# A change to a kernel

A Trainium2 kernel in raw Bass. Each change is traced through the code before it is run; then its result is given, and at the end why.

## The inputs

From the reference program:

~~~python
kernel_name = 'mk_xattn_ffn_d4_seqx_r8_c1eb67'
~~~

The reference program's inputs, by name, type and shape:

~~~text
x: float32 [4, 256, 256]
ctx_2048: float32 [4, 1601, 256]
pos_BxS2: int32 [4, 1601]
itok_BxS_4096_4607: int32 [4, 256]
L0_xattn_W_qkv: float32 [768, 256]
L0_xattn_W_o: float32 [256, 256]
L0_xattn_beta_q: float32 []
L0_xattn_beta_k: float32 []
L0_xattn_gate: float32 []
L0_xattn_log_tau: float32 []
L0_ffn_W1: float32 [8, 256, 512]
L0_ffn_b1: float32 [8, 512]
L0_ffn_W2: float32 [8, 512, 512]
L0_ffn_b2: float32 [8, 512]
L0_ffn_W3: float32 [8, 512, 256]
L0_ffn_b3: float32 [8, 256]
L0_ffn_Wg: float32 [256, 8]
L0_ffn_bg: float32 [8]
L1_xattn_Wq: float32 [2048, 256]
L1_xattn_Wk: float32 [512, 256]
L1_xattn_Wv: float32 [512, 256]
L1_xattn_Wo: float32 [256, 2048]
L1_xattn_q_norm_w: float32 [128]
L1_xattn_k_norm_w: float32 [128]
L1_ffn_weight: float32 [256, 256]
L1_ffn_scale_weight: float32 [256]
L1_ffn_bias: float32 [256]
L2_xattn_q_w: float32 [256, 256]
L2_xattn_q_b: float32 [256]
L2_xattn_k_w: float32 [256, 256]
L2_xattn_k_b: float32 [256]
L2_xattn_v_w: float32 [256, 256]
L2_xattn_v_b: float32 [256]
L2_xattn_k_img_w: float32 [256, 256]
L2_xattn_k_img_b: float32 [256]
L2_xattn_v_img_w: float32 [256, 256]
L2_xattn_v_img_b: float32 [256]
L2_xattn_o_w: float32 [256, 256]
L2_xattn_o_b: float32 [256]
L2_xattn_norm_q_w: float32 [256]
L2_xattn_norm_k_w: float32 [256]
L2_xattn_norm_k_img_w: float32 [256]
L2_ffn_Wg: float32 [256, 8]
L2_ffn_W1: float32 [8, 256, 352]
L2_ffn_W3: float32 [8, 256, 352]
L2_ffn_W2: float32 [8, 352, 256]
L2_ffn_sw1: float32 [256, 352]
L2_ffn_sw3: float32 [256, 352]
L2_ffn_sw2: float32 [352, 256]
L3_xattn_Wq: float32 [256, 2048]
L3_xattn_Wk: float32 [256, 512]
L3_xattn_Wv: float32 [256, 512]
L3_xattn_Wo: float32 [2048, 256]
L3_xattn_q_norm_w: float32 [128]
L3_xattn_k_norm_w: float32 [128]
L3_ffn_w_gate: float32 [256, 8]
L3_ffn_w_gate_up: float32 [8, 256, 256]
L3_ffn_w_down: float32 [8, 128, 256]
L3_ffn_w_sh_gate_up: float32 [256, 1024]
L3_ffn_w_sh_down: float32 [512, 256]
~~~

## The kernel

This version passes the check below. Parts that the changes do not touch are left out, as marked.

~~~python
import itertools
from contextlib import ExitStack
import concourse.bass as bass
import numpy as np
from concourse import mybir
from concourse.alu_op_type import AluOpType as ALU
F32 = mybir.dt.float32
F32R = mybir.dt.float32r
I32 = mybir.dt.int32
U32 = mybir.dt.uint32
ACT = mybir.ActivationFunctionType
AX = mybir.AxisListType
P = 128
B, S, D = 4, 256, 256
CTX = 1601
# ... lines 16 to 19 left out
CTILES = -(-CTX // P)
# ... lines 21 to 104 left out
def memory_attention(nc, m, w):
# ... lines 106 to 112 left out
    TURN = [(c, t0, min(t0 + 4, CTILES)) for t0 in range(0, CTILES, 4) for c in range(DC)]
# ... lines 114 to 120 left out
    with Stage(nc, "a0") as st:
# ... lines 122 to 125 left out
        rows = [st.sb(f"rows{i}", [P, CTILES, D]) for i in range(3)]
# ... lines 127 to 145 left out
        item_ready, item_hi, item_rest, item_free, s_ready, raw_ok, neg_ok, exp_ok, mask_ok = [
            st.sem(n) for n in "item_ready item_hi item_rest item_free s_ready raw_ok neg_ok exp_ok mask_ok".split()]
# ... lines 148 to 151 left out
        def number(b, task):
# ... lines 153 to 157 left out
        def parts(task):
            kind, k = task
            if kind == "CX":
                c, t0, t1 = TURN[k]
# ... lines 162 to 171 left out
        def load_first(sp):
# ... lines 173 to 177 left out
            sp.dma_start(rows[0][0:CLAST, CTILES - 1, :], w["ctx"][0, FULL:CTX, :]).then_inc(rows_in[0], 16)
# ... lines 179 to 185 left out
        with nc.Block(name="a0_all") as block:
            @block.sync
            def _(sp):
# ... lines 189 to 195 left out
                def store(b):
                    sp.wait_ge(item_free, number(b, ("CX", NT - 1)) + 1)
# ... lines 198 to 203 left out
                sp.dma_start(m.z_slots.rearrange("(p r) d -> p r d", p=P),
                             m.zero[:, :, :].to_broadcast([P, SLOTS // P, D])).then_inc(m.filled, 16)
# ... lines 206 to 210 left out
            def _(pe):
                def turn(b, task):
                    kind, k = task
                    i = number(b, task)
                    if i >= ring(i):
                        pe.wait_ge(item_free, i - ring(i) + 1)
                    out = bank(i)
                    if kind == "CX":
                        c, t0, t1 = TURN[k]
# ... lines 220 to 223 left out
                        else:
                            pe.wait_ge(first_rows[t0 // 4], 16)
# ... lines 226 to 237 left out
                    else:
                        pe.wait_ge(w_lo, 1)
                        pe.wait_ge(item_free, number(b, ("NX", 0)) + 1)
# ... lines 241 to 247 left out
                def rest(b, task):
# ... lines 249 to 252 left out
                    if width % 2:
                        c, t0, _t1 = TURN[task[1]]
# ... lines 255 to 272 left out
                def scores(b, q):
# ... lines 274 to 277 left out
                    for k, (a, e) in enumerate(CH):
                        n = 0
                        if q == 0:
                            pe.wait_ge(item_free, max(number(b, ("Q", DC - 1)), number(b, ("CX", DC * (k + 1) - 1))) + 1)
# ... lines 282 to 361 left out
            def _(act):
# ... lines 363 to 369 left out
                def low(b, task):
# ... lines 371 to 373 left out
                    act.activation(lo, bank(i)[:, 0:width], ACT.Copy).then_inc(item_free, 1)
# ... lines 375 to 452 left out
            def _(dve):
# ... lines 454 to 462 left out
                def normalise(b):
                    dve.wait_ge(rstd_ok, b + 1)
                    if b:
                        dve.wait_ge(item_ready, number(b - 1, ("NX", 0)) + 1)
                    for q in range(QT):
                        dve.tensor_scalar(z[:, q, :], m.x[:, QT * b + q, :], mv[:, q, 0:1], rstd[:, 1, q:q + 1],
                                          ALU.subtract, ALU.mult).then_inc(z_ok, 1)
# ... lines 470 to 539 left out
                def first_low(task):
# ... lines 541 to 543 left out
                    dve.tensor_tensor(lo, bank(i)[:, 0:width], hi.bitcast(F32), ALU.subtract).then_inc(item_free, 1)
# ... lines 545 to 596 left out
HD = 128
KVH, REP = 4, 4
# ... lines 599 to 624 left out
GROUPS = B * KVH
# ... lines 626 to 630 left out
def wanted(kind, g, i):
# ... lines 632 to 635 left out
    if kind in NEXT_BATCH:
        late = kind == "RS" or kind == "RA" and i >= 3
        return g % KVH == (KVH - 1 if late else KVH - 2) and g + KVH < GROUPS
    if kind in ("MX", "NB"):
# ... lines 640 to 642 left out
    if kind in ("OX", "Y"):
# ... lines 644 to 647 left out
def plan_groups(rope):
    turns = []
    for g in range(GROUPS + 1):
        for names in GROUP_TURNS[rope]:
            turns.append([task for task in (task_of(name, g) for name in names.split()) if wanted(*task)])
    return turns
def plan_first(rope):
    tasks = [task_of(name, KVH - 1) for name in FIRST_TASKS[rope].split()]
    return [[("W", KVH - 2, i) if kind == "V" else (kind, g, i) for kind, g, i in tasks]]
def grouped_attention(nc, m, name, w, rope):
    tiles = [(t * P, P if t < CTILES - 1 else CLAST, None) for t in range(CTILES)]
    if rope:
        tiles += [(CTX + q * P, P, q) for q in range(QT)]
    KT = len(tiles)
    NK = CTX + (S if rope else 0)
    GQ = REP * S
    NJ = GQ // P
    NG = 2
    JG = NJ // NG
    T = KT * NG
    UNITS = GROUPS * NG
# ... lines 669 to 673 left out
    KB = [(t0, min(t0 + 4, KT)) for t0 in range(0, KT, 4)]
    KEND = [t[0] for t in tiles] + [NK]
    SCALE = HD ** -0.5
    half = HD // 2
    with Stage(nc, name) as st:
# ... lines 679 to 684 left out
        qw = st.sb("qw", [P, HD])
        kw = st.sb("kw", [P, HD])
        WIDTHS = (DC * 2 * HD, DC * REP * HD, REP * D)
        wf = st.sb("wf", [P, max(WIDTHS)])
        wr = [[st.sb(f"wr{k}{i}", [P, n], F32R) for i in range(2)] for k, n in enumerate(WIDTHS)]
        k_rows = st.sb("k_rows", [P, KT, HD])
        v_rows = [st.sb(f"v_rows{i}", [P, KT, VW]) for i in range(2)]
        q_rows = st.sb("q_rows", [P, QT, REP, HD])
        k_sq = st.sb("k_sq", [P, 2, KT])
        k_rstd = st.sb("k_rstd", [P, 2, KT])
        q_sq = st.sb("q_sq", [P, 3, QT * REP])
        square = st.sb("square", [P, 6, HD])
# ... lines 697 to 703 left out
        o_rows = st.sb("o_rows", [P, NJ, HD])
        ot = [st.sb(f"ot{i}", [P, NJ * P], F32R) for i in range(2)]
        if rope:
            y_in = st.sb("y_in", [P, QT, D])
            cs = st.sb("cs", [P, 2, KT, half])
# ... lines 709 to 714 left out
            by_cos = st.sb("by_cos", [P, 4 * HD])
            by_sin = st.sb("by_sin", [P, 4 * HD])
        norm_in, zeroed = st.sem("norm_in"), st.sem("zeroed")
        ct_in = [st.sem(f"ct_in{i}") for i in range(2)]
        pos_in, rows_ok, angles, tab_ok = [st.sem(n) for n in "pos_in rows_ok angles tab_ok".split()]
        (pre0, pre1, pre2, w_hi, w_lo, dstep, pstep, var_ok, nrstd_ok, z_ok,
         item_ready, item_act, item_free, k_normed, q_scaled, k_ready, q_normed, spread_ok, negb_ok,
         st_ready, kept, peaked, shifted, exp_done, pv_done, o_done) = [st.sem(n) for n in (
             "pre0 pre1 pre2 w_hi w_lo dstep pstep var_ok nrstd_ok z_ok "
             "item_ready item_act item_free k_normed q_scaled k_ready q_normed spread_ok negb_ok "
             "st_ready kept peaked shifted exp_done pv_done o_done").split()]
        shifted_dve = st.sem("shifted_dve")
        pre = (pre0, pre1, pre2)
        end_turned, end_hi, end_lo, end_ready, end_done = [
            st.sem(n) for n in "end_turned end_hi end_lo end_ready end_done".split()]
        def peaks(n):
# ... lines 731 to 737 stand in the diff
            return ring[:, n % RING, :]
        def run(label, turns, attend):
            flat = [task for turn in turns for task in turn]
            items = [t for t in flat if t[0] in ("PX", "NX", "KV", "Q", "KX", "QX", "OX", "Y", "MX")]
            number = {task: i for i, task in enumerate(items)}
            acted = {task: i + 1 for i, task in enumerate(t for t in items if t[0] not in ("PX", "Y", "MX"))}
            weights = [t for t in flat if t[0] == "W"]
            splits = {task: i + 1 for i, task in enumerate(weights)}
            normed_k = {task: i + 1 for i, task in enumerate(t for t in flat if t[0] == "KN")}
            rotated_k = {task: i + 1 for i, task in enumerate(t for t in flat if t[0] == "KR" and t[2] % 2)}
            normed_q = {task: i + 1 for i, task in enumerate(t for t in flat if t[0] == "QN")}
            squared = [t for t in flat if t[0] == "KV"]
            norms = {(t[1] + 1 if attend else t[1]): t for t in flat if t[0] == "NX"}
            def turn_of_batch(g):
                return g // KVH + 1 if attend else 1
            def tokens_of(g):
                b = g // KVH + 1 if attend else 0
                return m.x[:, b * QT:(b + 1) * QT, :]
            ITEM_BANKS = (2, 3) if attend else (2, 3, 6, 7)
            ZEROED = 4 + (1 if rope else 0)
            NORMS = 3 if rope else 2
# ... lines 759 to 762 left out
            def bank(task):
                return ITEM_BANKS[number[task] % len(ITEM_BANKS)]
# ... lines 765 to 768 left out
            def staged(g, k):
                if attend:
# ... lines 771 to 773 left out
            def turned_keys(g, k, i):
                a0, e0 = KEND[KB[k][0]], KEND[KB[k][1]]
                return kt[i][:, a0:e0], e0 - a0
            with nc.Block(name=label) as block:
                @block.sync
                def _(sp):
                    def load_positions(b):
                        full = (CTILES - 1) * P
                        sp.dma_start(pos_i[0:CTILES - 1, :], w["pos"][b:b + 1, 0:full]
                                     .rearrange("a (t p) -> (a t) p", p=P)).then_inc(pos_in, 16)
                        sp.dma_start(pos_i[CTILES - 1:CTILES, 0:CLAST],
                                     w["pos"][b:b + 1, full:CTX]).then_inc(pos_in, 16)
                        sp.dma_start(pos_i[CTILES:KT, :], w["tok"][b:b + 1, :]
# ... lines 787 to 793 left out
                    def load_weights(g, k):
                        sp.dma_start(staged(g, k), (w["wkv"], w["wq"], w["wo"])[k][(g + 2) % KVH if k < 2 else g % KVH])\
                            .then_inc(pre[k], 16)
                    if not attend:
                        load_weights(KVH - 2, 0)
                        sp.dma_start(qw[:, :], w["qw"].partition_broadcast(P)).then_inc(norm_in, 16)
                        sp.dma_start(kw[:, :], w["kw"].partition_broadcast(P)).then_inc(norm_in, 16)
                        if rope:
# ... lines 802 to 805 left out
                        load_weights(KVH - 2, 1)
                        load_context(0, 1)
                        for k in (0, 1):
                            sp.wait_ge(w_lo, splits[("W", KVH - 2, k)])
                            load_weights(KVH - 1, k)
# ... lines 811 to 818 left out
                    def KV(g, t):
                        if g % KVH == KVH - 2 and t in (3, CTILES - 1) and g + KVH < GROUPS:
                            sp.wait_ge(item_ready, number[("KV", g, t)] + 1)
                            load_context(g // KVH + 1, 0 if t == 3 else 1)
                    def PR(g, _i):
                        b = g // KVH + 2
# ... lines 825 to 828 left out
                    if rope:
                        load_positions(1)
                    does = {"W": W, "KV": KV, "PR": PR}
# ... lines 832 to 836 left out
                def _(pe):
                    def begin(task):
                        i = number[task]
                        if i >= len(ITEM_BANKS):
                            pe.wait_ge(item_free, i - len(ITEM_BANKS) + 1)
                        return m.ps[:, bank(task), :]
                    def PX(g, _i):
                        out = begin(("PX", g, 0))
                        pe.wait_ge(rows_ok, turn_of_batch(g))
                        pe.transpose(out[:, 0:KT], pos_rows[:, :], m.ident[0:KT, 0:KT]).then_inc(item_ready, 1)
                    def NX(g, i):
                        pe.wait_ge(z_ok, QT * turn_of_batch(g))
# ... lines 849 to 854 left out
                    def KV(g, t):
# ... lines 856 to 860 left out
                        if t in (0, 4) and g % KVH == KVH - 1:
                            pe.wait_ge(ct_in[t // 4], 32 * turn_of_batch(g))
# ... lines 863 to 871 left out
                    def Q(g, q):
# ... lines 873 to 875 left out
                        if g in norms and q == 0:
                            pe.wait_ge(item_free, number[norms[g]] + 1)
# ... lines 878 to 885 left out
                    def KX(g, k):
                        out = begin(("KX", g, k))
                        t0, t1 = KB[k]
                        if rope:
                            pe.wait_ge(k_ready, rotated_k[("KR", g, 2 * k + 1)])
                        else:
                            pe.wait_ge(item_free, number[("KV", g, t1 - 1)] + 1)
# ... lines 893 to 897 left out
                    def QX(g, k):
                        out = begin(("QX", g, k))
                        pe.wait_ge(q_normed, normed_q[("QN", g, QT - 1)])
# ... lines 901 to 905 left out
                    def OX(g, k):
# ... lines 907 to 911 left out
                    def Y(g, q):
# ... lines 913 to 915 left out
                        pe.wait_ge(item_free, number[("OX", g, 1)] + 1)
# ... lines 917 to 925 left out
                    def MX(g, i):
# ... lines 927 to 931 left out
                    def NB(g, i):
                        u = unit_of(g, i)
                        pe.wait_ge(item_free, number[("MX", g, i)] + 1)
# ... lines 935 to 942 left out
                    def scores(n):
# ... lines 944 to 951 left out
                        if g and G == 0 and t % 4 == 0:
                            pe.wait_ge(item_free, number[("KX", g - 1, t // 4)] + 1)
                        if g and t == 0:
                            pe.wait_ge(item_free, number[("QX", g - 1, G)] + 1)
# ... lines 956 to 972 left out
                    def end_turn(k):
                        if k == 0:
                            pe.wait_ge(item_free, len(items))
                        pe.wait_ge(o_done, UNITS - NG + k + 1)
# ... lines 977 to 994 left out
                    does = {"PX": PX, "NX": NX, "KV": KV, "Q": Q, "KX": KX, "QX": QX, "OX": OX, "Y": Y, "MX": MX, "NB": NB}
# ... lines 996 to 1015 left out
                def _(act):
                    def W(g, k):
                        if loaded(g, k):
                            act.wait_ge(pre[k], 16 * loaded(g, k))
                        if k == 2 and ("Y", g, 1) in number:
                            act.wait_ge(item_ready, number[("Y", g, 1)] + 1)
                        act.activation(wr[k][0][:, :], staged(g, k), ACT.Copy).then_inc(w_hi, 1)
                    def begin(task):
                        act.wait_ge(item_ready, number[task] + 1)
# ... lines 1025 to 1027 left out
                    def KV(g, t):
# ... lines 1029 to 1033 left out
                        act.activation(square[0:r, i % 2, :], src[0:r, 0:HD], ACT.Square,
                                       accum_out=k_sq[0:r, 0, t:t + 1])
                        if attend and g:
                            act.wait_ge(pv_done, KT * (NG * g - 1) + t + 1)
                        act.activation(v_rows[(g + 1) % 2][0:r, t, 0:HD], src[0:r, HD:2 * HD], ACT.Copy)\
                           .then_inc(item_act, 1)
                    def Q(g, q):
# ... lines 1041 to 1045 left out
                        for h in range(REP):
                            i = q * REP + h
                            ins = act.activation(square[:, 2 + h, :], src[:, h * HD:(h + 1) * HD],
                                                 ACT.Square, accum_out=q_sq[:, 0, i:i + 1])
                        ins.then_inc(item_act, 1)
                    def KX(g, k):
                        hi, n = turned_keys(g, k, 0)
                        act.activation(hi, begin(("KX", g, k))[:, 0:n], ACT.Copy).then_inc(item_act, 1)
                    def QX(g, k):
                        act.activation(qt[0][:, k * 512:(k + 1) * 512], begin(("QX", g, k)), ACT.Copy)\
                           .then_inc(item_act, 1)
                    def OX(g, k):
                        act.activation(ot[0][:, k * 512:(k + 1) * 512], begin(("OX", g, k)), ACT.Copy)\
                           .then_inc(item_act, 1)
                    def keep(n):
# ... lines 1061 to 1063 left out
                        if g and G == 0 and t % 4 == 0:
                            act.wait_ge(k_normed, normed_k[("KN", g - 1, t // 4)])
# ... lines 1066 to 1080 left out
                    def RS(g, _i):
                        for i in range(2):
                            act.wait_ge(angles, 2 * (turn_of_batch(g) - 1) + i + 1)
                            act.activation(cs[:, i, :, :], cs[:, i, :, :], ACT.Sin).then_inc(tab_ok, 1)
# ... lines 1085 to 1087 left out
                    if not attend:
                        act.wait_ge(zeroed, ZEROED)
                    does = {"RS": RS, "W": W, "NX": NX, "KV": KV, "Q": Q, "KX": KX, "QX": QX, "OX": OX, "NB": NB}
                    for n, turn in enumerate(turns):
                        if attend and 0 <= n - EXP_LAG < TURNS:
                            exp(n - EXP_LAG)
                        if attend and n < TURNS:
                            keep(n)
                        for task, g, i in turn:
                            if task in does:
                                does[task](g, i)
                        if attend and n == END_AT:
                            end_high(0)
                    if attend:
                        end_high(1)
                @block.gpsimd
                def _(pool):
                    step = Step(pool, pstep)
                    def N(g, _i):
                        pool.wait_ge(var_ok, turn_of_batch(g))
                        pool.tensor_tensor(rstd[:, 1, :], rstd[:, 0, :], m.nhalf[:, 0:1].to_broadcast([P, QT]),
                                           ALU.pow).then_inc(nrstd_ok, 1)
                    def KN(g, c):
                        t0, t1 = KB[c]
                        pool.wait_ge(item_act, acted[("KV", g, t1 - 1)])
                        step(pool.tensor_scalar(k_sq[:, 1, t0:t1], k_sq[:, 0, t0:t1], 1.0 / HD, 1e-6, ALU.mult, ALU.add))
                        pool.tensor_tensor(k_rstd[:, (g + 1) % 2, t0:t1], k_sq[:, 1, t0:t1],
                                           m.nhalf[:, 0:1].to_broadcast([P, t1 - t0]), ALU.pow).then_inc(k_normed, 1)
                    def QN(g, q):
                        if q == 0:
                            pool.wait_ge(item_act, acted[("Q", g, QT - 1)])
                            step(pool.tensor_scalar(q_sq[:, 1, :], q_sq[:, 0, :], 1.0 / HD, 1e-6, ALU.mult, ALU.add))
                            step(pool.tensor_tensor(q_sq[:, 2, :], q_sq[:, 1, :],
                                                    m.nhalf[:, 0:1].to_broadcast([P, QT * REP]), ALU.pow))
                            step(pool.tensor_scalar(q_sq[:, 2, :], q_sq[:, 2, :], SCALE, None, ALU.mult))
                            pool.wait_ge(item_free, number[("Q", g, QT - 1)] + 1)
# ... lines 1124 to 1129 stand in the diff
                        if t == 0:
                            pool.wait_ge(negb_ok, u + 1)
                        pool.wait_ge(kept, n + 1)
                        pool.tensor_tensor(slot(n)[0:r, :], slot(n)[0:r, :], negb[0:r, u % 2, :], ALU.add)\
                            .then_inc(shifted, 1)
                    def GP(g, j):
                        k, t = PAIRS[j]
                        if j >= 4:
                            pool.wait_ge(m.added, j - 3)
                        pool.indirect_dma_start(out=got(j), out_offset=None, in_=m.y_slots,
                                                in_offset=bass.IndirectOffsetOnAxis(ap=m.slot[:, k, t:t + 1], axis=0))\
                            .then_inc(m.fetched[j % 4], 16)
                    if not attend:
                        if rope:
                            pool.memset(pos_i[:, :], 0).then_inc(zeroed, 1)
                        for i in range(2):
# ... lines 1146 to 1152 stand in the diff
                            shift(s)
                        for task, g, i in turn:
                            if task in does:
                                does[task](g, i)
                    if attend:
                        token_powers(pool, m, "f1" if rope else "f3", EARLY)
                @block.vector
                def _(dve):
                    step = Step(dve, dstep)
                    def W(g, k):
                        dve.wait_ge(w_hi, splits[("W", g, k)])
                        dve.tensor_tensor(wr[k][1][:, :], staged(g, k), wr[k][0][:, :].bitcast(F32),
                                          ALU.subtract).then_inc(w_lo, 1)
                    def begin(task):
                        if task in acted:
                            dve.wait_ge(item_act, acted[task])
                        else:
                            dve.wait_ge(item_ready, number[task] + 1)
                        return m.ps[:, bank(task), :]
                    def low(task, dst, hi, width):
                        src = begin(task)
                        dve.tensor_tensor(dst, src[:, 0:width], hi.bitcast(F32), ALU.subtract)\
                           .then_inc(item_free, 1)
# ... lines 1176 to 1182 left out
                    def N(g, _i):
                        if rope:
                            dve.wait_ge(m.added, 2 * TT if attend else 2 * QT)
                        for q in range(QT):
                            ins = dve.bn_stats(stats[:, q, :], tokens_of(g)[:, q, :])
                        step(ins)
                        for q in range(QT):
                            ins = dve.bn_aggr(mv[:, q, :], stats[:, q, :])
                        step(ins)
                        dve.tensor_scalar(rstd[:, 0, :], mv[:, :, 1], 1e-5, None, ALU.add).then_inc(var_ok, 1)
                    def NX(g, i):
                        low(("NX", g, i), flat2(zt[1][:, :, :]), flat2(zt[0][:, :, :]), 512)
                    def KV(g, t):
                        r = tiles[t][1]
                        src = begin(("KV", g, t))
                        dve.tensor_tensor(k_rows[0:r, t, :], src[0:r, 0:HD], kw[0:r, :], ALU.mult)\
                           .then_inc(item_free, 1)
                    def Q(g, q):
                        src = begin(("Q", g, q))
# ... lines 1202 to 1242 stand in the diff
                    def QX(g, k):
                        low(("QX", g, k), qt[1][:, k * 512:(k + 1) * 512], qt[0][:, k * 512:(k + 1) * 512], 512)
                    def OX(g, k):
                        low(("OX", g, k), ot[1][:, k * 512:(k + 1) * 512], ot[0][:, k * 512:(k + 1) * 512], 512)
                    def Y(g, q):
                        src = begin(("Y", g, q))
                        x = m.x[:, (g - 1) // KVH * QT + q, :]
                        dve.tensor_tensor(x, x, src[:, 0:D], ALU.add).then_inc(item_free, 1)
                    def highest(n):
                        u, t = divmod(n, KT)
                        r = tiles[t][1]
                        dve.wait_ge(kept, n + 1)
                        if t > 1:
                            dve.wait_ge(peaked, peaks(n - 1))
# ... lines 1257 to 1260 left out
                    def MX(g, i):
                        src = begin(("MX", g, i)).rearrange("p (j n) -> p j n", j=JG)
                        dve.tensor_reduce(negmax[:, unit_of(g, i) % 2, :].unsqueeze(2), src, AX.X, ALU.max, negate=True)\
                           .then_inc(item_free, 1)
# ... lines 1265 to 1271 left out
                    def outputs(u):
                        dve.wait_ge(pv_done, KT * (u + 1))
                        G = u % NG
                        o = m.ps[:, 6:8, :].rearrange("p b (i n) -> p (b i) n", i=2)
                        step(dve.reciprocal(rsum[:, :].unsqueeze(2), o[:, :, HD:VW]))
                        dve.tensor_tensor(o_rows[:, G * JG:(G + 1) * JG, :], o[:, :, 0:HD],
                                          rsum[:, :].unsqueeze(2).to_broadcast([P, JG, HD]), ALU.mult)\
                           .then_inc(o_done, 1)
                    def NZ(g, _i):
                        dve.wait_ge(nrstd_ok, turn_of_batch(g))
                        for q in range(QT):
                            dve.tensor_scalar(z[:, q, :], tokens_of(g)[:, q, :], mv[:, q, 0:1], rstd[:, 1, q:q + 1],
                                              ALU.subtract, ALU.mult).then_inc(z_ok, 1)
                    def PR(g, _i):
                        dve.wait_ge(pos_in, 48 * turn_of_batch(g))
                        dve.tensor_copy(pos_rows[:, :], pos_i[:, :]).then_inc(rows_ok, 1)
                    def PX(g, _i):
# ... lines 1289 to 1295 stand in the diff
                        magic = 12582912.0
                        PI = 3.1415925
                        cos, sin = cs[:, 0, :, :], cs[:, 1, :, :]
                        if i == 0:
                            step(dve.tensor_tensor(ang, pos_f[:, :].unsqueeze(2).to_broadcast([P, KT, half]),
                                                   invf[:, :].unsqueeze(1).to_broadcast([P, KT, half]), ALU.mult))
                        if i == 1:
                            step(dve.tensor_scalar(tmp, ang, 1.0 / (2 * np.pi), magic, ALU.mult, ALU.add))
                        if i == 2:
                            step(dve.tensor_scalar(tmp, tmp, -magic, None, ALU.add))
                        if i in (3, 4, 5):
                            step(dve.scalar_tensor_tensor(out=sin, in0=tmp, scalar=-(c1, c2, c3)[i - 3],
                                                          in1=ang if i == 3 else sin, op0=ALU.mult, op1=ALU.add))
                        if i == 6:
                            step(dve.tensor_scalar(cos, sin, np.pi / 2, None, ALU.add))
                        if i == 7:
                            step(dve.tensor_scalar(tmp, cos, np.pi, -2 * np.pi, ALU.is_gt, ALU.mult))
                        if i == 8:
                            step(dve.tensor_tensor(cos, cos, tmp, ALU.add))
                        if i == 9:
                            dve.tensor_scalar(cos, cos, PI, -PI, ALU.min, ALU.max).then_inc(angles, 1)
                            dve.tensor_scalar(sin, sin, PI, -PI, ALU.min, ALU.max).then_inc(angles, 1)
                    def end_low(k):
                        dve.wait_ge(end_hi, k + 1)
                        dve.tensor_tensor(ot[1][:, k * 512:(k + 1) * 512], m.ps[:, 2 + k, :],
                                          ot[0][:, k * 512:(k + 1) * 512].bitcast(F32), ALU.subtract).then_inc(end_lo, 1)
                    if not attend:
# ... lines 1323 to 1329 stand in the diff
                            outputs(v // KT - 1)
                        if attend and n < TURNS and n % KT:
                            highest(n)
                        if attend and 0 <= s < TURNS and by_turn[s]:
                            shift(s)
                        for task, g, i in turn:
                            if task in does:
                                does[task](g, i)
                        if attend and n == END_AT:
                            end_low(0)
                            token_statistics(dve, m, step, EARLY)
                    if attend:
                        outputs(UNITS - 1)
                        end_low(1)
                        for q in range(QT):
# ... lines 1345 to 1348 left out
        run(f"{name}_first", plan_first(rope), False)
        run(f"{name}_groups", plan_groups(rope), True)
# ... lines 1351 to 1371 left out
def gelu_experts(nc, m, w):
    H = 512
    HC = H // P
    NB, BS = SLOT_BLOCKS, SLOT_BLOCK
# ... lines 1376 to 1383 left out
    with Stage(nc, "f0") as st:
# ... lines 1385 to 1396 left out
        sums = [st.sb(f"sums{i}", [P, s + TT, NE]) for i, s in enumerate((1, 2, 4))]
# ... lines 1398 to 1403 left out
        after = st.sb("after", [P, NB, NE])
# ... lines 1405 to 1427 left out
        with nc.Block(name="f0_all") as block:
# ... lines 1429 to 1492 left out
            def _(pe):
                def rows(b):
# ... lines 1495 to 1590 left out
            def _(act):
# ... lines 1592 to 1601 left out
                def rows(b):
# ... lines 1603 to 1643 left out
            def _(dve):
                step = Step(dve, dstep)
                def normalise(hf):
                    for t in range(hf * HT, (hf + 1) * HT):
                        dve.wait_ge(m.root_ok, taken_of("f0", t))
                        dve.tensor_scalar(z[:, t, :], m.x[:, t, :], m.mv[:, t, 0:1], m.rstd[:, 1, t:t + 1],
                                          ALU.subtract, ALU.mult).then_inc(z_ok, 1)
# ... lines 1651 to 1658 left out
                def rows(b):
                    dve.wait_ge(zt_hi, b + 1)
                    dve.tensor_tensor(flat2(zt[1][:, :, :]), m.ps[:, 6 + b % 2, :],
                                      flat2(zt[0][:, :, :]).bitcast(F32), ALU.subtract).then_inc(zt_lo, 1)
                def unit(b, l, o):
# ... lines 1664 to 1666 left out
                    dve.tensor_tensor(h[l][1][:, o, :], full[:, u % 3, :], h[l][0][:, o, :].bitcast(F32),
                                      ALU.subtract).then_inc(lo_done, 1)
# ... lines 1669 to 1688 left out
                dve.tensor_tensor(flat2(z_r[1][:, :, :]), flat2(z[:, :, :]), flat2(z_r[0][:, :, :]).bitcast(F32),
                                  ALU.subtract).then_inc(z_lo, 1)
# ... lines 1691 to 1695 left out
                dve.tensor_tensor(gates.logit[:, :, :], gates.logit[:, :, :], each(gates.row[:, 0, :]),
                                  ALU.subtract).then_inc(shifted, 1)
# ... lines 1698 to 1718 left out
                dve.tensor_copy(hot_r[:, :, :], sums[0][:, 1:1 + TT, :]).then_inc(const_ok, 1)
# ... lines 1720 to 1778 left out
def silu_experts(nc, m, w, out):
    SHARED = 4
    ORDER = [NE + k for k in range(SHARED)] + list(range(NE))
    N = len(ORDER)
    GU, UW, HT = DC * 2 * P, (DC * 2 + 2) * P, TT // 2
    with Stage(nc, "f3") as st:
# ... lines 1785 to 1801 left out
        def products(i):
            return m.ps[:, 2 * (i % 2), :], m.ps[:, 2 * (i % 2) + 1, :]
# ... lines 1804 to 1807 left out
        with nc.Block(name="f3_all") as block:
# ... lines 1809 to 1884 left out
            def _(act):
# ... lines 1886 to 1894 left out
                def silu(i):
# ... lines 1896 to 1898 left out
                    act.activation(gate[:, i % 2, :], products(i)[0], ACT.Silu).then_inc(silu_done, 1)
# ... lines 1900 to 1921 left out
            def _(pool):
                def split(u):
                    pool.wait_ge(w_hi, u + 1)
                    pool.tensor_tensor(wr[1][:, u % 3, :], wf[:, u % 3, :], wr[0][:, u % 3, :].bitcast(F32),
                                       ALU.subtract).then_inc(w_lo, 1)
                def low(i):
                    u, hf = divmod(i, 2)
                    pool.wait_ge(h_hi, i + 1)
                    pool.tensor_tensor(h[1][:, u % 2, half(hf)], full[:, i % 2, :],
                                       h[0][:, u % 2, half(hf)].bitcast(F32), ALU.subtract).then_inc(h_lo, 1)
# ... lines 1932 to 1939 left out
            def _(dve):
                step = Step(dve, dstep)
                def normalise(hf):
                    for t in range(hf * HT, (hf + 1) * HT):
                        dve.wait_ge(m.root_ok, taken_of("f3", t))
                        dve.tensor_scalar(z[:, t, :], m.x[:, t, :], m.mv[:, t, 0:1], m.rstd[:, 1, t:t + 1],
                                          ALU.subtract, ALU.mult).then_inc(z_ok, 1)
                def rows_low(k):
                    hf, c = divmod(k, DC)
                    dve.wait_ge(zt_hi, k + 1)
                    dve.tensor_tensor(zt[1][:, c, half(hf)], m.ps[:, k, :], zt[0][:, c, half(hf)].bitcast(F32),
                                      ALU.subtract).then_inc(zt_lo, 1)
# ... lines 1952 to 1959 left out
                def shift_logits():
# ... lines 1961 to 1965 left out
                    dve.tensor_tensor(gates.logit[:, :, :], gates.logit[:, :, :], each(gates.row[:, 0, :]),
                                      ALU.subtract).then_inc(shifted, 1)
# ... lines 1968 to 2008 left out
                dve.tensor_tensor(gates.wg[1][:, :, :], gates.wg_f[:, :, :], gates.wg[0][:, :, :].bitcast(F32),
                                  ALU.subtract).then_inc(wg_split, 1)
# ... lines 2011 to 2023 left out
def capacity_experts(nc, m, w):
# ... lines 2025 to 2027 left out
    HC = len(SIZES)
    N = HC
# ... lines 2030 to 2032 left out
    with Stage(nc, "f2") as st:
# ... lines 2034 to 2058 left out
        arrived = [st.sem(f"w_in{i}") for i in range(N)]
# ... lines 2060 to 2071 left out
        def products(i):
            return m.ps[:, 2 * (i % 2), :], m.ps[:, 2 * (i % 2) + 1, :]
        def sent_bank(t):
            return m.ps[:, 4 + t // 2, (t % 2) * D:(t % 2 + 1) * D]
        with nc.Block(name="f2_all") as block:
# ... lines 2077 to 2093 left out
            def _(pe):
# ... lines 2095 to 2151 left out
                def send(t):
                    if t == 0:
                        pe.wait_ge(zr_lo, 1)
                        pe.wait_ge(full_done, 2 * N)
# ... lines 2156 to 2185 left out
                def send_back(e):
                    if e == 0:
                        pe.wait_ge(fb_ok, 1)
                        pe.wait_ge(y_done, N * TT)
# ... lines 2190 to 2231 left out
            def _(act):
# ... lines 2233 to 2239 left out
                def silu(i):
# ... lines 2241 to 2244 left out
                    act.activation(gate[0:r, i % 2, :], products(i)[0][0:r, :], ACT.Silu).then_inc(silu_done, 1)
# ... lines 2246 to 2289 left out
            def _(pool):
# ... lines 2291 to 2294 left out
                def low(i):
# ... lines 2296 to 2298 left out
                    pool.tensor_tensor(h[1][0:r, u % 2, half(hf)], full[0:r, i % 2, :],
                                       h[0][0:r, u % 2, half(hf)].bitcast(F32), ALU.subtract).then_inc(h_lo, 1)
# ... lines 2301 to 2318 left out
            def _(dve):
                step = Step(dve, dstep)
                def normalise(hf):
                    for t in range(hf * HT, (hf + 1) * HT):
                        dve.wait_ge(m.root_ok, taken_of("f2", t))
                        dve.tensor_scalar(z[:, t, :], m.x[:, t, :], m.mv[:, t, 0:1], m.rstd[:, 1, t:t + 1],
                                          ALU.subtract, ALU.mult).then_inc(z_ok, 1)
                def rows_low(k):
                    hf, c = divmod(k, DC)
                    dve.wait_ge(zt_hi, k + 1)
                    dve.tensor_tensor(zt[1][:, c, half(hf)], m.ps[:, k, :], zt[0][:, c, half(hf)].bitcast(F32),
                                      ALU.subtract).then_inc(zt_lo, 1)
# ... lines 2331 to 2339 left out
                def shift_logits():
# ... lines 2341 to 2343 left out
                    dve.tensor_tensor(gates.logit[:, :, :], gates.logit[:, :, :], each(gates.row[:, 0, :]),
                                      ALU.subtract).then_inc(shifted, 1)
# ... lines 2346 to 2397 left out
                def expert_low(e):
                    dve.wait_ge(oe_hi, e + 1)
                    dve.tensor_tensor(oe[1][:, e % 2, :], m.ps[:, 2 + e % 2, 0:D], oe[0][:, e % 2, :].bitcast(F32),
                                      ALU.subtract).then_inc(oe_lo, 1)
# ... lines 2402 to 2405 left out
                dve.tensor_tensor(gates.wg[1][:, :, :], gates.wg_f[:, :, :], gates.wg[0][:, :, :].bitcast(F32),
                                  ALU.subtract).then_inc(wg_split, 1)
# ... lines 2408 to 2515 left out
def image_text_attention(nc, m, w, linear):
# ... lines 2517 to 2520 left out
    STK = 64
# ... lines 2522 to 2542 left out
    number = {task: k for k, task in enumerate(slots)}
# ... lines 2544 to 2546 left out
    with Stage(nc, "a2") as st:
# ... lines 2548 to 2556 left out
        q_rows = st.sb("q_rows", [P, QT, D])
        k_rows = st.sb("k_rows", [P, KT, D])
# ... lines 2559 to 2601 left out
        def turned_queries(h, bank, i):
            rows = slice(STK * i, STK * (i + 1))
# ... lines 2604 to 2623 left out
        with nc.Block(name="a2_all") as block:
# ... lines 2625 to 2648 left out
            def _(pe):
                def begin(task):
                    k = number[task]
                    if k >= 3:
                        old = slots[k - 3]
                        pe.wait_ge(freed[old[0]], nth[old] * (2 if old[0] in ("QX", "QB") else 1))
# ... lines 2655 to 2693 left out
                def KX(h, i):
# ... lines 2695 to 2709 left out
                def QX(h, i):
# ... lines 2711 to 2716 left out
                def R(h, j):
# ... lines 2718 to 2720 left out
                    if j % (2 * QH) == 0:
                        pe.wait_ge(kx_done, nth[("KX", h, keys_of(k) - 1)])
                    if j == 0:
                        pe.wait_ge(qx_done, 2 * nth[("QX", h, 0)])
                    pe.matmul(out[:, 0:e - a], qt[h % 2][:, hp, i * S + q * P:i * S + (q + 1) * P],
                              kt[h % 2][:, hp, a:e], start=True, stop=True).then_inc(r_ready, 1)
                def OX(g, i):
# ... lines 2728 to 2740 left out
                def Y(b, q):
# ... lines 2742 to 2797 left out
                does = {"NX": NX, "QP": QP, "KP": KP, "VP": VP, "KX": KX, "QX": QX, "QB": QB, "R": R, "OX": OX,
# ... lines 2799 to 2818 left out
            def _(act):
# ... lines 2820 to 2846 left out
                def KH(h, half):
# ... lines 2848 to 2854 left out
                    else:
                        act.wait_ge(kx_ready, nth[("KX", h - 1, KT // 2 - 1)])
# ... lines 2857 to 2860 left out
                def KX(h, i):
                    act.wait_ge(kx_ready, nth[("KX", h, i)])
                    act.activation(kt[h % 2][:, :, 2 * i * P:(2 * i + 2) * P],
                                   slot(("KX", h, i)).rearrange("p (a n) -> p a n", a=2), ACT.Copy).then_inc(kx_done, 1)
# ... lines 2865 to 2873 left out
                def QX(h, i):
                    act.wait_ge(qx_ready, nth[("QX", h, i)])
                    act.activation(*turned_queries(h, slot(("QX", h, i)), 0), ACT.Copy).then_inc(qx_done, 1)
# ... lines 2877 to 2891 left out
                does = {"W": W, "NX": NX, "SQ": SQ, "QQ": QQ, "KH": KH, "KX": KX, "QS": QS, "QX": QX, "QB": QB, "OR": OR}
# ... lines 2893 to 2919 left out
            def _(pool):
# ... lines 2921 to 2933 left out
                def KN(b, k):
# ... lines 2935 to 2941 left out
                def QN(b, _i):
# ... lines 2943 to 2945 left out
                    scale_rows(q_rows[:, :, :], KT, KT + QT, 2).then_inc(qn_done, 1)
# ... lines 2947 to 2955 left out
                for t, (_a, r, _g) in enumerate(tiles):
                    if r < P:
                        pool.memset(k_rows[:, t, :], 0.0).then_inc(zeroed, 1)
# ... lines 2959 to 2973 left out
                does = {"NS": NS, "KN": KN, "QN": QN, "QS": QS, "XB": XB}
# ... lines 2975 to 2979 left out
            def _(dve):
# ... lines 2981 to 2993 left out
                def NZ(b, _i):
# ... lines 2995 to 2997 left out
                    for q in range(QT):
                        dve.tensor_scalar(z[:, q, :], tokens(b)[:, q, :], mv[:, q, 0:1], rstd[:, 1, q:q + 1],
                                          ALU.subtract, ALU.mult).then_inc(z_ok, 1)
                def NL(b, i):
                    dve.wait_ge(nx_hi, b + 1)
                    dve.tensor_tensor(flat2(zt[1][:, :, :]), slot(("NX", b, i)), flat2(zt[0][:, :, :]).bitcast(F32),
                                      ALU.subtract).then_inc(nx_lo, 1)
# ... lines 3005 to 3034 left out
                def KL(h, half):
                    dve.wait_ge(kh_done, nth[("KH", h, half)])
                    cols = slice(SPLIT[half], SPLIT[half + 1])
                    dve.tensor_tensor(k_st[:, cols, :, K_LO:K_LO + HDS],
                                      k_rows[:, cols, quad(h)].rearrange("p t (h d) -> p t h d", h=QH),
                                      k_st[:, cols, :, K_HI:K_HI + HDS].bitcast(F32), ALU.subtract).then_inc(kl_done, 1)
                def QL(h, _i):
                    dve.wait_ge(qs_hi, nth[("QS", h, 0)])
                    dve.tensor_tensor(q_st[h % 2][:, :, :, HDS:2 * HDS],
                                      q_rows[:, :, quad(h)].rearrange("p q (h d) -> p q h d", h=QH),
                                      q_st[h % 2][:, :, :, 0:HDS].bitcast(F32), ALU.subtract).then_inc(qs_lo, 1)
                def QX(h, i):
                    dve.wait_ge(qx_ready, nth[("QX", h, i)])
                    dve.tensor_copy(*turned_queries(h, slot(("QX", h, i)), 1)).then_inc(qx_done, 1)
# ... lines 3049 to 3067 left out
                def OX(g, i):
# ... lines 3069 to 3078 left out
                def OL(b, i):
                    dve.wait_ge(or_hi, b + 1)
                    dve.tensor_tensor(flat2(ot[1][:, :, :]), slot(("OR", b, i)), flat2(ot[0][:, :, :]).bitcast(F32),
                                      ALU.subtract).then_inc(or_lo, 1)
                def Y(b, q):
                    dve.wait_ge(y_ready, nth[("Y", b, q)])
                    dve.wait_ge(xb_done, b + 1)
                    dve.tensor_tensor(tokens(b)[:, q, :], tokens(b)[:, q, :], slot(("Y", b, q))[:, 0:D], ALU.add)\
                       .then_inc(y_done, 1)
                does = {"W": W, "NS": NS, "NZ": NZ, "NL": NL, "QP": QP, "KP": KP, "VP": VP, "ND": ND, "KL": KL, "QL": QL, "R": R,
                        "QX": QX, "QB": QB, "TS": TS, "OX": OX, "OL": OL, "Y": Y}
                def lin_normalise(hf):
                    for t in range(hf * HT, (hf + 1) * HT):
                        dve.wait_ge(m.root_ok, taken_of("f1", t))
                        dve.tensor_scalar(lin_z(t), m.x[:, t, :], m.mv[:, t, 0:1], m.rstd[:, 1, t:t + 1],
                                          ALU.subtract, ALU.mult).then_inc(lin_z_ok, 1)
                def lin_rows_low(k):
# ... lines 3096 to 3098 left out
                    dve.tensor_tensor(lin_zt[1][:, c, cols], m.ps[:, 4 + k, :], lin_zt[0][:, c, cols].bitcast(F32),
                                      ALU.subtract).then_inc(lin_lo, 1)
# ... lines 3101 to 3109 left out
                dve.tensor_tensor(lin_wr[1], lin_wf[:, :, :], lin_wr[0].bitcast(F32), ALU.subtract).then_inc(lin_w_lo, 1)
# ... lines 3111 to 3180 left out
    I = sgu.shape[1] // 2
# ... lines 3182 to 3257 left out
~~~

## The check

Each version is built for the chip and then run in the instruction-level simulator with its race detector on. The run must end, and the outputs must be finite and agree with the reference within bounds. A version can fail by a data race, a semaphore race, a deadlock, NaN or inf, wrong values, a read of memory that it has not written, or a refusal by the build. The simulator fills memory that was never written with NaN and refuses most reads of bytes that still belong to an earlier tile.

## Change 1, to the kernel above

~~~diff
--- before.py
+++ after.py
@@ -731,7 +731,7 @@
             return n - n // KT
         def by_vector(n):
             u, t = divmod(n, KT)
-            return t % 3 == 1 if rope and u < UNITS - 1 else t % 2 == 1
+            return t % 4 == 3 if not rope and u < UNITS - 1 else t % 2 == 1
         by_turn = [by_vector(n) for n in range(TURNS)]
         shifts = {v: list(itertools.accumulate(int(b == v) for b in by_turn)) for v in (False, True)}
         def slot(n):
@@ -1124,6 +1124,41 @@
                         rows = q_rows[:, q, :, :]
                         pool.tensor_tensor(rows, rows, q_sq[:, 2, q * REP:(q + 1) * REP].unsqueeze(2)
                                            .to_broadcast([P, REP, HD]), ALU.mult).then_inc(q_scaled if rope else q_normed, 1)
+                    def products(rows, n, cos, sin):
+                        bc = by_cos[:, 0:n * HD].rearrange("p (n i d) -> p n i d", n=n, i=2)
+                        bs = by_sin[:, 0:n * HD].rearrange("p (n i d) -> p n i d", n=n, i=2)
+                        pool.tensor_tensor(bs, rows, sin, ALU.mult)
+                        step(pool.tensor_tensor(bc, rows, cos, ALU.mult))
+                    def sums(rows, n, done):
+                        bc = by_cos[:, 0:n * HD].rearrange("p (n i d) -> p n i d", n=n, i=2)
+                        bs = by_sin[:, 0:n * HD].rearrange("p (n i d) -> p n i d", n=n, i=2)
+                        pool.tensor_tensor(rows[:, :, 0, :], bc[:, :, 0, :], bs[:, :, 1, :], ALU.subtract)
+                        step(pool.tensor_tensor(rows[:, :, 1, :], bc[:, :, 1, :], bs[:, :, 0, :], ALU.add))
+                        pool.engine_nop().then_inc(done, 1)
+                    def KR(g, i):
+                        c = i // 2
+                        t0, t1 = KB[c]
+                        n = t1 - t0
+                        rows = k_rows[:, t0:t1, :].rearrange("p n (i d) -> p n i d", i=2)
+                        if i % 2:
+                            sums(rows, n, k_ready)
+                            return
+                        if g % KVH == KVH - 1:
+                            pool.wait_ge(tab_ok, 2 * turn_of_batch(g))
+                        pool.wait_ge(item_free, number[("KV", g, t1 - 1)] + 1)
+                        products(rows, n, cs[:, 0, t0:t1, :].unsqueeze(2).to_broadcast([P, n, 2, half]),
+                                 cs[:, 1, t0:t1, :].unsqueeze(2).to_broadcast([P, n, 2, half]))
+                    def QR(g, i):
+                        q = i // 2
+                        rows = q_rows[:, q, :, :].rearrange("p n (i d) -> p n i d", i=2)
+                        if i % 2:
+                            sums(rows, REP, q_normed)
+                            return
+                        if g % KVH == KVH - 1:
+                            pool.wait_ge(tab_ok, 2 * turn_of_batch(g))
+                        pool.wait_ge(q_scaled, normed_q[("QN", g, q)])
+                        products(rows, REP, cs[:, 0, CTILES + q, :].unsqueeze(1).unsqueeze(1).to_broadcast([P, REP, 2, half]),
+                                 cs[:, 1, CTILES + q, :].unsqueeze(1).unsqueeze(1).to_broadcast([P, REP, 2, half]))
                     def shift(n):
                         u, t = divmod(n, KT)
                         r = tiles[t][1]
@@ -1146,7 +1181,7 @@
                             pool.memset(v_rows[i][:, :, HD:VW], 1.0).then_inc(zeroed, 1)
                         pool.memset(k_rows[:, CTILES - 1, :], 0.0).then_inc(zeroed, 1)
                         pool.memset(k_sq[:, :, :], 1.0).then_inc(zeroed, 1)
-                    does = {"N": N, "KN": KN, "QN": QN, "GP": GP}
+                    does = {"N": N, "KN": KN, "QN": QN, "KR": KR, "QR": QR, "GP": GP}
                     for n, turn in enumerate(turns):
                         s = n - SHIFT_LAG
                         if attend and 0 <= s < TURNS and not by_turn[s]:
@@ -1202,41 +1237,6 @@
                         dve.tensor_tensor(q_rows[:, q, :, :], src.rearrange("p (h n) -> p h n", h=REP),
                                           qw[:, :].unsqueeze(1).to_broadcast([P, REP, HD]), ALU.mult)\
                            .then_inc(item_free, 1)
-                    def products(rows, n, cos, sin):
-                        bc = by_cos[:, 0:n * HD].rearrange("p (n i d) -> p n i d", n=n, i=2)
-                        bs = by_sin[:, 0:n * HD].rearrange("p (n i d) -> p n i d", n=n, i=2)
-                        dve.tensor_tensor(bs, rows, sin, ALU.mult)
-                        step(dve.tensor_tensor(bc, rows, cos, ALU.mult))
-                    def sums(rows, n, done):
-                        bc = by_cos[:, 0:n * HD].rearrange("p (n i d) -> p n i d", n=n, i=2)
-                        bs = by_sin[:, 0:n * HD].rearrange("p (n i d) -> p n i d", n=n, i=2)
-                        dve.tensor_tensor(rows[:, :, 0, :], bc[:, :, 0, :], bs[:, :, 1, :], ALU.subtract)
-                        step(dve.tensor_tensor(rows[:, :, 1, :], bc[:, :, 1, :], bs[:, :, 0, :], ALU.add))
-                        dve.engine_nop().then_inc(done, 1)
-                    def KR(g, i):
-                        c = i // 2
-                        t0, t1 = KB[c]
-                        n = t1 - t0
-                        rows = k_rows[:, t0:t1, :].rearrange("p n (i d) -> p n i d", i=2)
-                        if i % 2:
-                            sums(rows, n, k_ready)
-                            return
-                        if g % KVH == KVH - 1:
-                            dve.wait_ge(tab_ok, 2 * turn_of_batch(g))
-                        dve.wait_ge(item_free, number[("KV", g, t1 - 1)] + 1)
-                        products(rows, n, cs[:, 0, t0:t1, :].unsqueeze(2).to_broadcast([P, n, 2, half]),
-                                 cs[:, 1, t0:t1, :].unsqueeze(2).to_broadcast([P, n, 2, half]))
-                    def QR(g, i):
-                        q = i // 2
-                        rows = q_rows[:, q, :, :].rearrange("p n (i d) -> p n i d", i=2)
-                        if i % 2:
-                            sums(rows, REP, q_normed)
-                            return
-                        if g % KVH == KVH - 1:
-                            dve.wait_ge(tab_ok, 2 * turn_of_batch(g))
-                        dve.wait_ge(q_scaled, normed_q[("QN", g, q)])
-                        products(rows, REP, cs[:, 0, CTILES + q, :].unsqueeze(1).unsqueeze(1).to_broadcast([P, REP, 2, half]),
-                                 cs[:, 1, CTILES + q, :].unsqueeze(1).unsqueeze(1).to_broadcast([P, REP, 2, half]))
                     def KX(g, k):
                         hi, n = turned_keys(g, k, 0)
                         low(("KX", g, k), turned_keys(g, k, 1)[0], hi, n)
@@ -1289,7 +1289,9 @@
                         src = begin(("PX", g, 0))
                         step(dve.tensor_copy(pos_f[:, :], src[:, 0:KT]))
                         dve.engine_nop().then_inc(item_free, 1)
-                    def RA(_g, i):
+                    def RA(g, i):
+                        if i == 3 and attend:
+                            dve.wait_ge(k_ready, rotated_k[("KR", g - 1, 2 * len(KB) - 1)])
                         c1 = 6.28125
                         c2 = float(np.float32(0.0019353071795864769))
                         c3 = 2 * np.pi - c1 - c2
@@ -1323,7 +1325,7 @@
                         dve.wait_ge(zeroed, ZEROED)
                         dve.wait_ge(norm_in, 16 * NORMS)
                     does = {"GA": GA, "PR": PR, "PX": PX, "RA": RA, "W": W, "N": N, "NZ": NZ, "NX": NX, "KV": KV, "Q": Q,
-                            "KR": KR, "QR": QR, "KX": KX, "QX": QX, "OX": OX, "Y": Y, "MX": MX}
+                            "KX": KX, "QX": QX, "OX": OX, "Y": Y, "MX": MX}
                     for n, turn in enumerate(turns):
                         v, s = n - VALUE_LAG, n - SHIFT_LAG
                         if attend and 0 < v < TURNS and v % KT == 0:
~~~

### Trace

1. Hunks in order.
- `by_vector`: with rope, DVE shifts every odd `t`. Without rope, `t % 4 == 3` in all units but the last, which keeps odd `t`. This feeds `by_turn` and `shifts`, and through them `shifted` and `shifted_dve`.
- Pool gains `products`, `sums`, `KR`, `QR`. Buffers: `by_cos`, `by_sin`, `k_rows`, `q_rows`, `cs`. Semaphores: `tab_ok`, `item_free`, `q_scaled`, `k_ready`, `q_normed`, `pstep`.
- Pool's `does` gains KR and QR.
- The same functions leave DVE.
- `RA(g, i)` gains a wait on `k_ready` at `i == 3` in the attend run.
- DVE's `does` loses KR and QR.

2. Split of the shifts. With rope, KT = 13 + 2 = 15, so DVE takes 1,3,...,13 and Pool 0,2,...,14. Without rope, KT = 13: DVE takes 3, 7, 11 and Pool the other ten. For the last unit DVE takes 1,3,...,11. `shifts` is accumulated from the same `by_turn` that both engines test, so counts follow the choice. Pool has `if t == 0: pool.wait_ge(negb_ok, u + 1)`, and `t == 0` is on Pool under both formulas, so Pool's wait stays.

3. Does DVE's own shift lean on `t == 1`? Its body is left out. Without rope the first DVE shift of a unit moves from 1 to 3, so a wait attached only to `t == 1` would be skipped. At turn n, however, `highest(n)` runs before `shift(s)` and waits `kept >= n + 1`. ACT runs `keep(n)` at turn n, after all tasks of earlier turns. NB is a task on ACT and must precede Pool's `t == 0` shift of that unit, three turns before the `t == 3` one. If `kept` is raised by `keep`, as its name says, NB of the unit is covered by then on a FIFO engine. The left-out lines prevent a full closure, but the printed order leans to safe.

4. Operands of the new Pool instructions. `rows` is [128, n, 2, 64] in SBUF, with n = 4 or 3 for keys and 4 for queries. `bc` and `bs` have the same shape inside 512 columns: 4 * 128 = 512. `cos` is [128, n, 2 (step 0), 64]. All are fp32 in SBUF, no PSUM is involved, and Pool already runs `tensor_tensor` with broadcast inputs in QN. The shapes equal those DVE ran. Closed.

5. Order inside Pool. `products` issues `bs`, then `step(...bc)`. `sums` writes half 0, then steps half 1, then `engine_nop().then_inc(done, 1)`. Can the step on the second instruction miss the first? The Trainium skill's GPSIMD page warns that consecutive Pool instructions are no barrier between cores, and that core k serves its own 16 partitions of each one in turn. A completion needs all eight cores, and each core finished its share of the first before starting the second. So the step after `bc` covers `bs`, and the step in `sums` covers both halves before `done`. All four operands use the same partitions. The next `products` overwrites `bs` only after that step. Interleaving of KR and QR follows the same turn lists as before, so the use of the scratch halves is unchanged.

6. Readers of the signals. `KX(g, k)` waits `k_ready >= rotated_k[("KR", g, 2*k+1)]`: one increment per odd KR, now from Pool alone. `q_normed` under rope gets one increment per odd QR, and QN goes to `q_scaled`. `QX` waits for QN(g, 1), whose count is two per group; QT = 256/128 = 2 and QR gives two. Counts agree and each semaphore has one producer engine.

7. Rows overwritten by the next group. DVE's KV(g+1, t) writes `k_rows`, and DVE no longer runs KR itself. What orders it behind Pool's KR(g)? DVE's KX(g, k) stands earlier among its items: it waits `item_act`, ACT waited `item_ready`, and PE's KX waited `k_ready`. That chain passes through Pool's last write. The transpose had to precede the overwrite before this change as well, since PE read those rows. For queries, DVE's QX(g, k) has the chain through `q_normed`. Pool's QR reads after its own `q_scaled` wait, and QN waited `item_free` of Q(g, 1). Closed.

8. Inputs of KR. `pool.wait_ge(item_free, number[("KV", g, t1 - 1)] + 1)` covers DVE's k_rows writes. Tile 12 has 1601 - 1536 = 65 rows, and the rest come from Pool's memset in the first run. Is that memset ordered before Pool's read? DVE waits `zeroed` before its tasks, so the `item_free` wait carries it back to Pool. Closed.

9. Tables. `cs` is rewritten by RA from i = 3 in groups 3, 7, 11. The old readers KR(2, ·) and QR(2, ·) are now on another engine. The new wait names KR(2, 7): KB has 4 chunks, so 2*4 - 1 = 7, odd and therefore a key of `rotated_k`. In-order Pool work covers every KR of group 2.

10. QR(2, ·) has no wait of its own in RA. Could it still read `cs`? `scores` for t = 0 of group 3 waits `item_free` for QX(2, G), and PE's QX waits for both QR sums. DVE processes QX(2, 0) itself, and DVE's `highest(n)` from t = 1 of group 3 depends on those scores. RA(3, 3) would have to stand in DVE's stream before QX(2, 0), in the first turn of group 3 or sooner, to be exposed. The turn strings are left out. A placement that early would also have put RA near KR(2, 7) in the old stream, where RA had to follow all its readers in DVE order. In that old order QR(2, ·) preceded RA(3, 3), and the chain closes if QX(2, 0) does too, or if Pool runs QR before KR(2, 7).

11. New table readers. Pool's KR(3, 0) and QR(3, 0) wait `tab_ok >= 2 * turn_of_batch(g)`, both ACT Sin results. For groups 4 to 6 the tables are already ordered by Pool's earlier wait. In the first run `attend` is false, RA has no added wait, and there are no older readers. For groups 0 to 2 the tables come from the previous block.

12. Deadlock. DVE at RA(3, 3) needs Pool's KR(2, 7), which needs KV of group 2, already behind DVE, and Pool's shifts of earlier turns. Pool at KR(3, 0) needs RS on ACT, thus RA(3, 9) on DVE, which the old stream placed before KR(3, 0). Pool's shift of a turn stands before its tasks. No printed wait points forward in both directions, so no cycle appears.

13. Weighing. Arithmetic is unchanged, so wrong values are unlikely. The riskiest new access is Pool's read of `cs` against RA's rewrite, closed for keys by the added `k_ready` wait and for queries by the QX chain, with the turn strings unseen. Next is DVE's shift from t = 3. Both lean to ordered. The forecast is a pass, with a data race as the main alternative.

Verdict before the run: it passes the check (chance of passing: 77 in 100).

### Result

The version passed the check. It also gave the right result on a Trainium2 chip.

## Why change 1 passed

A near version failed with a data race:

~~~text
RaceCondition: Single-core race (core 0)
WRITE(a1_cs) without proper synchronization with prior op READ(a1_cs) which is Pool instruction #308, but this WRITE is only synchronized with Pool instructions through #307.
Prior Instruction I-19063 :  PL TensorTensor wait:S[a1_item_free]>=80 out=[dt.float32@a1_by_sin_set:[[512, 128], [1, 384]]] in=[dt.float32@a1_k_rows_set+1536:[[1920, 128], [1, 384]], dt.float32@a1_cs_set+1728:[[1920, 128], [64, 3], [0, 2], [1, 64]]] op=AluOpType.mult 
[cut]
~~~

From that version to this one:

~~~diff
--- before.py
+++ after.py
@@ -1290,5 +1290,7 @@
                         step(dve.tensor_copy(pos_f[:, :], src[:, 0:KT]))
                         dve.engine_nop().then_inc(item_free, 1)
-                    def RA(_g, i):
+                    def RA(g, i):
+                        if i == 3 and attend:
+                            dve.wait_ge(k_ready, rotated_k[("KR", g - 1, 2 * len(KB) - 1)])
                         c1 = 6.28125
                         c2 = float(np.float32(0.0019353071795864769))
~~~

The weakest place is the `cs` table. While KR ran on DVE, its reads and RA's rewrite shared one in-order queue. With KR on Pool, that queue order is gone, and with it DVE's own `step` waits behind those reads, which showed them finished.

In the attend run RA's `i == 3` writes `sin`, and `wanted` places it in groups 3, 7 and 11, while Pool may still be rotating keys of the group before. The near version lacks only the wait, and its message names a Pool read at `a1_cs_set+1728` over 3 blocks: 15 * 64 + 12 * 64 = 1728, the sine rows of tiles 12 to 14. That is the `bs` product of the last key chunk, covered only "through #307". The write is not named; it is likely the `scalar_tensor_tensor` at `i == 3`, the first write of `sin`.

`dve.wait_ge(k_ready, rotated_k[("KR", g - 1, 2 * len(KB) - 1)])` names KR(g - 1, 7), the sums after that product. Its `engine_nop` signals after `step`, so both table reads are finished. The deciding rule comes from the code and the message: a rewrite must be ordered after the other engine's last read. `and attend` skips the first run, which `plan_first` builds from names of group KVH - 1 = 3; the strings are left out, but no printed line gives it a KR of group 2.

The trace in hindsight. The forecast was right. Step 9 decided it: it found the rewrite in groups 3, 7 and 11, the moved readers, and the wait on KR(2, 7), whose index recounts as 2*4 - 1. The near version's message confirms that hazard.

Steps 3 and 10 rested on left-out lines: DVE's shift body and the turn strings. Step 10 closed the query reads only conditionally, and step 12 found no cycle among printed waits. The pass shows no race or deadlock in the simulated program; the chip run shows only a right result there. Which line orders the QR reads stays unprinted.

To carry over. When reads of a reused table move from the engine that rewrites it to another engine, check that the first rewrite waits on a signal raised after the moved engine's last read.
